# Cross-round handshakes reworked: a seeded `stored` semaphore for the output stores, and the Vector engine's round-start ordering for `y`

A Trainium2 kernel in raw Bass, reviewed for correctness before it was run.

## The reference

~~~python
import numpy as np
import jax
import jax.numpy as jnp
def _softmax(x, axis=-1):
    return jax.nn.softmax(x, axis=axis)
def _gelu(x):
    return jax.nn.gelu(x, approximate=True)
def _silu(x):
    return jax.nn.silu(x)
def _sigmoid(x):
    return jax.nn.sigmoid(x)
def _layernorm(x, axis=-1, eps=1e-05):
    m = jnp.mean(x, axis=axis, keepdims=True)
    v = jnp.var(x, axis=axis, keepdims=True)
    return (x - m) / jnp.sqrt(v + eps)
def _scatter_add(tgt, idx, src, axis=0):
    return tgt.at[idx].add(src)
def _segment_sum(src, seg, n):
    return jax.ops.segment_sum(src, seg, n)
kernel_name = 'mk_adj_seq_d4_adj_r2_8ef9cc'
def setup_inputs(seed: int=0):
    np.random.seed(seed)
    _w = jnp.asarray
    def _rec_inputs():
        import jax
        import jax.numpy as jnp
        _gk = jax.random.key(seed)
        x = -0.0002928 + 1 * jax.random.normal(jax.random.fold_in(_gk, 1), (64, 128, 256), jnp.float32)
        _a = jax.random.bernoulli(jax.random.fold_in(_gk, 2), 0.125, (64, 128, 128))
        adj = _a.astype(jnp.int32)
        return (x, adj)
    x, adj = _rec_inputs()
    def _L0_gnn_setup():
        import jax, jax.numpy as jnp
        import numpy as np
        HIDDEN = 256
        NHEADS = 8
        ALPHA = 0.1
        NUM_HOP = 4
        MASK_VAL = -16384.0
        LN_EPS = 1e-05
        key = jax.random.key(seed)
        ks = jax.random.split(key, 10)
        B, N, H = (8, 512, HIDDEN)
        s = 1.0 / np.sqrt(H)
        x = jax.random.normal(ks[0], (B, N, H), dtype=jnp.float32)
        adj = jax.random.randint(ks[1], (B, N, N), 0, 2, dtype=jnp.int32)
        Wq = jax.random.uniform(ks[2], (H, H), jnp.float32, -s, s)
        bq = jax.random.uniform(ks[3], (H,), jnp.float32, -s, s)
        Wk = jax.random.uniform(ks[4], (H, H), jnp.float32, -s, s)
        bk = jax.random.uniform(ks[5], (H,), jnp.float32, -s, s)
        Wv = jax.random.uniform(ks[6], (H, H), jnp.float32, -s, s)
        bv = jax.random.uniform(ks[7], (H,), jnp.float32, -s, s)
        gamma = jnp.ones((H,), jnp.float32)
        beta = jnp.zeros((H,), jnp.float32)
        return {'x': x, 'adj': adj, 'Wq': Wq, 'bq': bq, 'Wk': Wk, 'bk': bk, 'Wv': Wv, 'bv': bv, 'gamma': gamma, 'beta': beta}
    _L0_gnn_all = _L0_gnn_setup()
    _L0_gnn_in = {k: v for k, v in _L0_gnn_all.items() if k in ('Wq', 'bq', 'Wk', 'bk', 'Wv', 'bv', 'gamma', 'beta')}
    del _L0_gnn_all
    def _L1_gnn_setup():
        import jax, jax.numpy as jnp
        import numpy as np
        import math
        D = 256
        B, L = (8, 1024)
        EPS = 1e-05
        def layer_norm(y, gamma, beta):
            mu = jnp.mean(y, axis=-1, keepdims=True)
            var = jnp.mean(jnp.square(y - mu), axis=-1, keepdims=True)
            return (y - mu) * jax.lax.rsqrt(var + EPS) * gamma + beta
        key = jax.random.key(seed)
        ks = jax.random.split(key, 8)
        s = 1.0 / math.sqrt(D)
        x = jax.random.normal(ks[0], (B, L, D), dtype=jnp.float32)
        adj = jax.random.randint(ks[1], (B, L, L), 0, 2, dtype=jnp.int32)
        Wq = jax.random.normal(ks[2], (D, D), dtype=jnp.float32) * s
        Wk = jax.random.normal(ks[3], (D, D), dtype=jnp.float32) * s
        Wv = jax.random.normal(ks[4], (D, D), dtype=jnp.float32) * s
        Wo = jax.random.normal(ks[5], (D, D), dtype=jnp.float32) * s
        bo = jnp.zeros((D,), dtype=jnp.float32)
        gamma = jnp.ones((D,), dtype=jnp.float32)
        beta = jnp.zeros((D,), dtype=jnp.float32)
        return {'x': x, 'adj': adj, 'Wq': Wq, 'Wk': Wk, 'Wv': Wv, 'Wo': Wo, 'bo': bo, 'gamma': gamma, 'beta': beta}
    _L1_gnn_all = _L1_gnn_setup()
    _L1_gnn_in = {k: v for k, v in _L1_gnn_all.items() if k in ('Wq', 'Wk', 'Wv', 'Wo', 'bo', 'gamma', 'beta')}
    del _L1_gnn_all
    def _L2_gnn_setup():
        import jax, jax.numpy as jnp
        import numpy as np
        B, N, D, H = (4, 1024, 256, 8)
        HD = D // H
        EPS = 1e-05
        key = jax.random.key(seed)
        ks = jax.random.split(key, 12)
        x = jax.random.normal(ks[0], (B, N, D), dtype=jnp.float32)
        adj = jax.random.randint(ks[1], (B, N, N), 0, 2, dtype=jnp.int32)
        adj = jnp.maximum(adj, jnp.eye(N, dtype=jnp.int32)[None, :, :])
        s = 1.0 / np.sqrt(D)
        Wq = jax.random.uniform(ks[2], (D, D), jnp.float32, -s, s)
        bq = jnp.zeros((D,), jnp.float32)
        Wk = jax.random.uniform(ks[3], (D, D), jnp.float32, -s, s)
        bk = jnp.zeros((D,), jnp.float32)
        Wv = jax.random.uniform(ks[4], (D, D), jnp.float32, -s, s)
        bv = jnp.zeros((D,), jnp.float32)
        Wo = jax.random.uniform(ks[5], (D, D), jnp.float32, -s, s)
        bo = jnp.zeros((D,), jnp.float32)
        gamma = jnp.ones((D,), jnp.float32)
        beta = jnp.zeros((D,), jnp.float32)
        return {'x': x, 'adj': adj, 'Wq': Wq, 'bq': bq, 'Wk': Wk, 'bk': bk, 'Wv': Wv, 'bv': bv, 'Wo': Wo, 'bo': bo, 'gamma': gamma, 'beta': beta}
    _L2_gnn_all = _L2_gnn_setup()
    _L2_gnn_in = {k: v for k, v in _L2_gnn_all.items() if k in ('Wq', 'bq', 'Wk', 'bk', 'Wv', 'bv', 'Wo', 'bo', 'gamma', 'beta')}
    del _L2_gnn_all
    def _L3_gnn_setup():
        import jax, jax.numpy as jnp
        import numpy as np
        B, N, H, D = (8, 512, 256, 4)
        EPS = 1e-08
        LN_EPS = 1e-05
        def _linear(x, W, b):
            return x @ W.T + b
        key = jax.random.key(seed)
        ks = jax.random.split(key, 20)
        inp = {'adj': jax.random.randint(ks[0], (B, N, N), 0, D + 1, dtype=jnp.int32), 'relative_pos': jax.random.randint(ks[1], (B, N, N), 0, 16, dtype=jnp.int32), 'hid': jax.random.normal(ks[2], (B, N, H), dtype=jnp.float32), 'Wd': jax.random.normal(ks[3], (H, D * H), dtype=jnp.float32) * (1.0 / np.sqrt(D * H)), 'bd': jnp.zeros((H,), jnp.float32)}
        s = 1.0 / np.sqrt(H)
        for i, nm in enumerate(['ri', 'rh', 'zi', 'zh', 'ni', 'nh']):
            inp['W' + nm] = jax.random.normal(ks[4 + i], (H, H), dtype=jnp.float32) * s
            inp['b' + nm] = jnp.zeros((H,), jnp.float32)
        inp['gamma'] = jnp.ones((H,), jnp.float32)
        inp['beta'] = jnp.zeros((H,), jnp.float32)
        return inp
    _L3_gnn_all = _L3_gnn_setup()
    _L3_gnn_in = {k: v for k, v in _L3_gnn_all.items() if k in ('Wd', 'bd', 'Wri', 'bri', 'Wrh', 'brh', 'Wzi', 'bzi', 'Wzh', 'bzh', 'Wni', 'bni', 'Wnh', 'bnh', 'gamma', 'beta')}
    del _L3_gnn_all
    return {'x': x, 'adj': adj, 'L0_gnn_Wq': _L0_gnn_in['Wq'], 'L0_gnn_bq': _L0_gnn_in['bq'], 'L0_gnn_Wk': _L0_gnn_in['Wk'], 'L0_gnn_bk': _L0_gnn_in['bk'], 'L0_gnn_Wv': _L0_gnn_in['Wv'], 'L0_gnn_bv': _L0_gnn_in['bv'], 'L0_gnn_gamma': _L0_gnn_in['gamma'], 'L0_gnn_beta': _L0_gnn_in['beta'], 'L1_gnn_Wq': _L1_gnn_in['Wq'], 'L1_gnn_Wk': _L1_gnn_in['Wk'], 'L1_gnn_Wv': _L1_gnn_in['Wv'], 'L1_gnn_Wo': _L1_gnn_in['Wo'], 'L1_gnn_bo': _L1_gnn_in['bo'], 'L1_gnn_gamma': _L1_gnn_in['gamma'], 'L1_gnn_beta': _L1_gnn_in['beta'], 'L2_gnn_Wq': _L2_gnn_in['Wq'], 'L2_gnn_bq': _L2_gnn_in['bq'], 'L2_gnn_Wk': _L2_gnn_in['Wk'], 'L2_gnn_bk': _L2_gnn_in['bk'], 'L2_gnn_Wv': _L2_gnn_in['Wv'], 'L2_gnn_bv': _L2_gnn_in['bv'], 'L2_gnn_Wo': _L2_gnn_in['Wo'], 'L2_gnn_bo': _L2_gnn_in['bo'], 'L2_gnn_gamma': _L2_gnn_in['gamma'], 'L2_gnn_beta': _L2_gnn_in['beta'], 'L3_gnn_Wd': _L3_gnn_in['Wd'], 'L3_gnn_bd': _L3_gnn_in['bd'], 'L3_gnn_Wri': _L3_gnn_in['Wri'], 'L3_gnn_bri': _L3_gnn_in['bri'], 'L3_gnn_Wrh': _L3_gnn_in['Wrh'], 'L3_gnn_brh': _L3_gnn_in['brh'], 'L3_gnn_Wzi': _L3_gnn_in['Wzi'], 'L3_gnn_bzi': _L3_gnn_in['bzi'], 'L3_gnn_Wzh': _L3_gnn_in['Wzh'], 'L3_gnn_bzh': _L3_gnn_in['bzh'], 'L3_gnn_Wni': _L3_gnn_in['Wni'], 'L3_gnn_bni': _L3_gnn_in['bni'], 'L3_gnn_Wnh': _L3_gnn_in['Wnh'], 'L3_gnn_bnh': _L3_gnn_in['bnh'], 'L3_gnn_gamma': _L3_gnn_in['gamma'], 'L3_gnn_beta': _L3_gnn_in['beta']}
def reference(x, adj, L0_gnn_Wq, L0_gnn_bq, L0_gnn_Wk, L0_gnn_bk, L0_gnn_Wv, L0_gnn_bv, L0_gnn_gamma, L0_gnn_beta, L1_gnn_Wq, L1_gnn_Wk, L1_gnn_Wv, L1_gnn_Wo, L1_gnn_bo, L1_gnn_gamma, L1_gnn_beta, L2_gnn_Wq, L2_gnn_bq, L2_gnn_Wk, L2_gnn_bk, L2_gnn_Wv, L2_gnn_bv, L2_gnn_Wo, L2_gnn_bo, L2_gnn_gamma, L2_gnn_beta, L3_gnn_Wd, L3_gnn_bd, L3_gnn_Wri, L3_gnn_bri, L3_gnn_Wrh, L3_gnn_brh, L3_gnn_Wzi, L3_gnn_bzi, L3_gnn_Wzh, L3_gnn_bzh, L3_gnn_Wni, L3_gnn_bni, L3_gnn_Wnh, L3_gnn_bnh, L3_gnn_gamma, L3_gnn_beta):
    import jax
    import jax.numpy as jnp
    def _L0_gnn_ref(x, adj, Wq, bq, Wk, bk, Wv, bv, gamma, beta):
        import jax, jax.numpy as jnp
        import numpy as np
        HIDDEN = 256
        NHEADS = 8
        ALPHA = 0.1
        NUM_HOP = 4
        MASK_VAL = -16384.0
        LN_EPS = 1e-05
        B, N, H = x.shape
        u = H // NHEADS
        q = x @ Wq.T + bq
        k = x @ Wk.T + bk
        v = x @ Wv.T + bv
        qh = q.reshape(B, N, NHEADS, u).transpose(0, 2, 1, 3)
        kh = k.reshape(B, N, NHEADS, u).transpose(0, 2, 1, 3)
        vh = v.reshape(B, N, NHEADS, u).transpose(0, 2, 1, 3)
        scores = jnp.einsum('bhnd,bhmd->bhnm', qh, kh)
        mask = (adj == 0)[:, None, :, :]
        scores = jnp.where(mask, MASK_VAL, scores)
        pros = jax.nn.softmax(scores, axis=-1)
        z_init = vh
        z = z_init
        for _ in range(NUM_HOP):
            z = (1.0 - ALPHA) * jnp.einsum('bhnm,bhmd->bhnd', pros, z) + ALPHA * z_init
        h_prime = z.transpose(0, 2, 1, 3).reshape(B, N, H)
        y = x + h_prime
        mu = jnp.mean(y, axis=-1, keepdims=True)
        var = jnp.mean((y - mu) ** 2, axis=-1, keepdims=True)
        return (y - mu) / jnp.sqrt(var + LN_EPS) * gamma + beta
    def _L1_gnn_ref(x, adj, Wq, Wk, Wv, Wo, bo, gamma, beta):
        import jax, jax.numpy as jnp
        import numpy as np
        import math
        D = 256
        B, L = (8, 1024)
        EPS = 1e-05
        def layer_norm(y, gamma, beta):
            mu = jnp.mean(y, axis=-1, keepdims=True)
            var = jnp.mean(jnp.square(y - mu), axis=-1, keepdims=True)
            return (y - mu) * jax.lax.rsqrt(var + EPS) * gamma + beta
        d_out = Wq.shape[1]
        scale = 1.0 / math.sqrt(d_out)
        Q = x @ Wq
        K = x @ Wk
        V = x @ Wv
        sc = jnp.einsum('bld,bmd->blm', Q, K) * scale
        mask = adj == 0
        sc = jnp.where(mask, -jnp.inf, sc)
        all_inf = jnp.all(mask, axis=-1, keepdims=True)
        sc = jnp.where(all_inf, 0.0, sc)
        w = jax.nn.softmax(sc, axis=-1)
        out = jnp.einsum('blm,bmd->bld', w, V)
        y = x + out @ Wo + bo
        return layer_norm(y, gamma, beta)
    def _L2_gnn_ref(x, adj, Wq, bq, Wk, bk, Wv, bv, Wo, bo, gamma, beta):
        import jax, jax.numpy as jnp
        import numpy as np
        B, N, D, H = (4, 1024, 256, 8)
        HD = D // H
        EPS = 1e-05
        b, n, d = x.shape
        scale = 1.0 / np.sqrt(HD).astype(np.float32)
        q = (x @ Wq + bq).reshape(b, n, H, HD)
        k = (x @ Wk + bk).reshape(b, n, H, HD)
        v = (x @ Wv + bv).reshape(b, n, H, HD)
        scores = jnp.einsum('bnhd,bmhd->bhnm', q, k) * scale
        mask = (adj == 0)[:, None, :, :]
        scores = jnp.where(mask, jnp.float32(-jnp.inf), scores)
        attn = jax.nn.softmax(scores, axis=-1)
        h = jnp.einsum('bhnm,bmhd->bnhd', attn, v).reshape(b, n, d)
        h = h @ Wo + bo
        y = h + x
        mu = jnp.mean(y, axis=-1, keepdims=True)
        var = jnp.mean(jnp.square(y - mu), axis=-1, keepdims=True)
        return (y - mu) * jax.lax.rsqrt(var + EPS) * gamma + beta
    def _L3_gnn_ref(adj, relative_pos, hid, Wd, bd, Wri, bri, Wrh, brh, Wzi, bzi, Wzh, bzh, Wni, bni, Wnh, bnh, gamma, beta):
        import jax, jax.numpy as jnp
        import numpy as np
        B, N, H, D = (8, 512, 256, 4)
        EPS = 1e-08
        LN_EPS = 1e-05
        def _linear(x, W, b):
            return x @ W.T + b
        dt = hid.dtype
        labels = jnp.arange(1, D + 1, dtype=adj.dtype)
        mask = (adj[None] == labels[:, None, None, None]).astype(dt)
        weight = mask / (jnp.sum(mask, axis=-1, keepdims=True) + EPS)
        agg = jnp.einsum('dbmn,bnh->bmdh', weight, hid).reshape(hid.shape[0], hid.shape[1], D * H)
        out = jax.nn.relu(_linear(agg, Wd, bd))
        r = jax.nn.sigmoid(_linear(out, Wri, bri) + _linear(hid, Wrh, brh))
        z = jax.nn.sigmoid(_linear(out, Wzi, bzi) + _linear(hid, Wzh, bzh))
        n = jnp.tanh(_linear(out, Wni, bni) + r * _linear(hid, Wnh, bnh))
        out = (1.0 - z) * n + z * hid
        mu = jnp.mean(out, axis=-1, keepdims=True)
        var = jnp.var(out, axis=-1, keepdims=True)
        return (out - mu) / jnp.sqrt(var + LN_EPS) * gamma + beta
    x = _L0_gnn_ref(x, adj, L0_gnn_Wq, L0_gnn_bq, L0_gnn_Wk, L0_gnn_bk, L0_gnn_Wv, L0_gnn_bv, L0_gnn_gamma, L0_gnn_beta)
    x = _L1_gnn_ref(x, adj, L1_gnn_Wq, L1_gnn_Wk, L1_gnn_Wv, L1_gnn_Wo, L1_gnn_bo, L1_gnn_gamma, L1_gnn_beta)
    x = _L2_gnn_ref(x, adj, L2_gnn_Wq, L2_gnn_bq, L2_gnn_Wk, L2_gnn_bk, L2_gnn_Wv, L2_gnn_bv, L2_gnn_Wo, L2_gnn_bo, L2_gnn_gamma, L2_gnn_beta)
    x = _L3_gnn_ref(adj, adj, x, L3_gnn_Wd, L3_gnn_bd, L3_gnn_Wri, L3_gnn_bri, L3_gnn_Wrh, L3_gnn_brh, L3_gnn_Wzi, L3_gnn_bzi, L3_gnn_Wzh, L3_gnn_bzh, L3_gnn_Wni, L3_gnn_bni, L3_gnn_Wnh, L3_gnn_bnh, L3_gnn_gamma, L3_gnn_beta)
    return x
_drawn_inputs = setup_inputs
def setup_inputs(seed=0):
    import zlib
    import numpy as np
    out = dict(_drawn_inputs(seed))
    spreads = {'L0_gnn_gamma': (1.0, 0.2),
     'L0_gnn_beta': (0.0, 0.1),
     'L1_gnn_bo': (0.0, 0.1),
     'L1_gnn_gamma': (1.0, 0.2),
     'L1_gnn_beta': (0.0, 0.1),
     'L2_gnn_bq': (0.0, 0.8),
     'L2_gnn_bk': (0.0, 0.8),
     'L2_gnn_bv': (0.0, 0.1),
     'L2_gnn_bo': (0.0, 0.1),
     'L2_gnn_gamma': (1.0, 0.2),
     'L2_gnn_beta': (0.0, 0.1),
     'L3_gnn_bd': (0.0, 0.1),
     'L3_gnn_bri': (0.0, 0.657),
     'L3_gnn_brh': (0.0, 0.677),
     'L3_gnn_bzi': (0.0, 0.1),
     'L3_gnn_bzh': (0.0, 0.1),
     'L3_gnn_bni': (0.0, 0.1),
     'L3_gnn_bnh': (0.0, 0.1),
     'L3_gnn_gamma': (1.0, 0.2),
     'L3_gnn_beta': (0.0, 0.1)}
    factors = {'L0_gnn_bq': 5.099, 'L0_gnn_bk': 8.0, 'L3_gnn_Wri': 2.967}
    for name, (base, spread) in spreads.items():
        noise = np.random.default_rng([zlib.crc32(name.encode()), seed]).standard_normal(out[name].shape)
        drawn = base * np.exp(spread * noise) if base else spread * noise
        out[name] = jnp.asarray(drawn.astype(out[name].dtype))
    for name, factor in factors.items():
        out[name] = (out[name] * factor).astype(out[name].dtype)
    return out
~~~

## The kernel before

This version passed the check below.

Parts that the change does not touch are left out, as marked.

~~~python
from contextlib import ExitStack
import numpy as np
import concourse.bass as bass
from concourse import mybir
P = 128
GRAPHS = 64
D = 256
NC = D // P
HEADS = 8
HD = D // HEADS
HC = P // HD
LABELS = 4
G = 2
UNITS = 2
ROUNDS = GRAPHS // (G * UNITS)
GN = G * P
LN_EPS = 1e-5
DEG_EPS = 1e-8
ALPHA = 0.1
HOPS = 4
ALU = mybir.AluOpType
ACT = mybir.ActivationFunctionType
AX_X = mybir.AxisListType.X
# ... lines 24 to 26 left out
SLOTS = ["q0", "k0", "v0", "q2", "k2", "v2", "d0", "d1", "d2", "d3",
         "ri", "zi", "ni", "rh", "zh", "nh"]
LOADED = len(SLOTS)
SLOT = {n: i for i, n in enumerate(SLOTS + ["g1", "vo1"])}
COLS = ["bq0", "bk0", "bv0", "bq2", "bk2", "bv2", "bd", "bri", "brh", "bzi", "bzh", "bni", "bnh",
        "gamma0", "beta0", "gamma1", "beta1", "gamma2", "beta2"]
COL = {n: NC * i for i, n in enumerate(COLS)}
ROWS = ["gamma0", "beta0", "gamma1", "beta1", "gamma2", "beta2", "gamma3", "beta3", "bo1", "bo2"]
ROW = {n: i for i, n in enumerate(ROWS)}
# ... lines 36 to 48 left out
DVE_OWN = 190
POOL_OWN = 8
def gnn_program(nc, x, xt, adj, weights, l1_weights, wo2, cols, rows, out):
    ctx = ExitStack()
    with ctx:
        def sb(name, shape, dt=F32):
            return ctx.enter_context(nc.sbuf_tensor(name, shape, dt))
        def sem(name):
            return ctx.enter_context(nc.semaphore(name))
# ... lines 58 to 87 left out
        E = per_unit("E", [P, G, NC, HC, P])
        PT = per_unit("PT", [P, G, NC, HC, P])
# ... lines 90 to 107 left out
        ps = [[ctx.enter_context(nc.psum_tensor(f"bank_{u}_{b}", [P, 512], F32)) for b in range(4)]
# ... lines 109 to 135 left out
        n_t = signal("n_t", 3)
        xn_ready = signal("xn_ready", 4)
        wm_cnt = signal("wm_cnt", 1)
        wm_ready = signal("wm_ready", 1)
# ... lines 140 to 144 left out
        out_t = signal("out_t", 1)
        out32 = signal("out32", 1)
        out_ready = signal("out_ready", 1)
        gates = signal("gates", 3)
        gate_ready = signal("gate_ready", 3)
        r_used = signal("r_used", 1)
        mixed = signal("mixed", 1)
        mixed_t = signal("mixed_t", 1)
        stored = signal("stored", 16)
        w_loaded = [sem(f"w_loaded_{j}") for j in range(LOADED // 4 + 1)]
        c_loaded, w_split, w_read, l1_prod, consts = (
            sem(n) for n in ("c_loaded", "w_split", "w_read", "l1_prod", "consts"))
        wmade = sem("wmade")
        dve_own, pool_own = Own(sem("dve_own"), DVE_OWN), Own(sem("pool_own"), POOL_OWN)
        dve_pre, pool_pre = sem("dve_pre"), sem("pool_pre")
        UR = range(UNITS)
        ORDER = [(step, u) for step in
                 ["in", "qkv0", "soft0", "hop0", "hop1", "hop2", "hop3", "norm1", "l1a", "l1b", "norm2",
                  "qkv2", "soft2", "pv2", "norm3", "agg", "out", "gate", "fin"] for u in UR]
        x_v = x.rearrange("(r u g) n d -> r u n g d", u=UNITS, g=G)
        xt_v = xt.rearrange("(r u g) (c p) n -> r u p c g n", u=UNITS, g=G, p=P)
        adj_v = adj.rearrange("(r u g) n m -> r u n g m", u=UNITS, g=G)
        out_v = out.rearrange("(r u g) n d -> r u n g d", u=UNITS, g=G)
        def rowc(name, n=G):
            return row[:, ROW[name]:ROW[name] + 1, :].to_broadcast([P, n, D])
        def colc(name, c):
            return col[:, COL[name] + c:COL[name] + c + 1]
        def flat(t):
            return t[:].rearrange("p a b -> p (a b)")
        stage = [kblk[j][:].rearrange("p c g h n -> p (c g h n)").rearrange("p (s c d) -> p s c d", s=4, c=NC)
                 for j in UR]
        WR = LOADED // 4
        block = ctx.enter_context(nc.Block())
        @block.sync
        def _(sp):
            sp.dma_start(col[:], cols).then_inc(c_loaded, 16)
            sp.dma_start(row[:], rows.unsqueeze(0).to_broadcast([P, len(ROWS), D])).then_inc(c_loaded, 16)
            sp.dma_start(wo2_sb[:], wo2).then_inc(c_loaded, 16)
            for j in range(WR):
                if j >= 2:
                    sp.wait_ge(w_split, j - 1)
                sp.dma_start(stage[j % 2], weights[:, 4 * j:4 * j + 4]).then_inc(w_loaded[j], 16)
            sp.wait_ge(w_split, WR - 1)
            sp.dma_start(stage[WR % 2], l1_weights).then_inc(w_loaded[WR], 16)
            def load(r, u):
                sp.dma_start(x_in[u][:], x_v[r, u]).then_inc(loaded[u], 16)
                for c in range(NC):
                    sp.dma_start(xt_in[u][:, c], xt_v[r, u][:, c]).then_inc(loaded[u], 16)
                sp.dma_start(adj_in[u][:], adj_v[r, u]).then_inc(loaded[u], 16)
            def store(r, u, it):
                sp.wait_ge(xn_ready[u], xn_ready.at(it, 4))
                sp.dma_start(out_v[r, u], xnat[u][:]).then_inc(stored[u], 16)
            for u in UR:
                load(0, u)
            with sp.Fori(0, ROUNDS - 1) as it:
                for u in UR:
                    sp.wait_ge(adj_ready[u], adj_ready.at(it, 1))
                    sp.wait_ge(nrm_ready[u], nrm_ready.at(it, 1))
                    load(it + 1, u)
                for u in UR:
                    store(it, u, it)
            for u in UR:
                store(ROUNDS - 1, u, ROUNDS - 1)
                sp.wait_ge(stored[u], 16 * ROUNDS)
        @block.tensor
        def _(pe):
            def split_product(o, w, n, xh, xl, first, last, count=1):
                for kc in range(NC):
                    for j, (a, b) in enumerate(((w_hi, xh), (w_hi, xl), (w_lo, xh))):
                        mm = nc.tensor.matmul(o[0], a[:, n, kc, o[1] * P:(o[1] + 1) * P], b(kc),
                                              start=first and kc == 0 and j == 0,
                                              stop=last and kc == NC - 1 and j == 2)
                return mm
            def project(bank, names, u):
                for oc in range(NC):
                    for i, (n, hi, lo) in enumerate(names):
                        mm = split_product((bank[:, oc * GN:(oc + 1) * GN], oc), None, SLOT[n], hi, lo,
                                           i == 0, i == len(names) - 1)
                return mm
            pe.wait_ge(w_loaded[WR], 16)
            s = stage[WR % 2]
            for b, (i, j) in enumerate(((0, 1), (2, 3))):
                for kc in range(NC):
                    for jc in range(NC):
                        mm = nc.tensor.matmul(ps[0][b][:, kc * D:(kc + 1) * D], s[:, i, jc, kc * P:(kc + 1) * P],
                                              s[:, j, jc, :], start=jc == 0, stop=jc == NC - 1)
                mm.then_inc(l1_prod, 1)
            pe.wait_ge(wmade, 1)
            with pe.Fori(0, ROUNDS) as it:
                def x_parts(u):
                    return (lambda kc: xT_hi[u][:, kc, :], lambda kc: xT_lo[u][:, kc, :])
                for step, u in ORDER:
                    b = ps[u]
                    if step in ("qkv0", "qkv2"):
                        L = int(step[-1])
                        a = 0 if L == 0 else 1
                        pe.wait_ge(xt_ready[u], xt_ready.at(it, L + 1))
                        for i, n in enumerate("qkv"):
                            project(b[i], [(f"{n}{L}", *x_parts(u))], u).then_inc(proj[u], 1)
                        pe.wait_ge(v_ready[u], v_ready.at(it, a + 1))
                        for g in range(G):
                            for c in range(NC):
                                mm = nc.tensor.transpose(b[3][:, (g * NC + c) * P:(g * NC + c + 1) * P],
                                                         vT[u][:, c, g * P:(g + 1) * P], ident[:])
                        mm.then_inc(vback[u], 1)
                        pe.wait_ge(q_ready[u], q_ready.at(it, L + 1))
                        pe.wait_ge(kblk_ready[u], kblk_ready.at(it, a + 1))
                        for g in range(G):
                            for c in range(NC):
                                if (g, c) == (1, 1):
                                    pe.wait_ge(vn_ready[u], vn_ready.at(it, L + 1))
                                nc.tensor.matmul(b[g * NC + c][:, :], qT[u][:, c, g * P:(g + 1) * P],
                                                 kblk[u][:, c, g].rearrange("p h n -> p (h n)"),
                                                 start=True, stop=True).then_inc(s_ready[u], 1)
                    if step in ("soft0", "soft2"):
                        k0 = 0 if step == "soft0" else 5
                        for g in range(G):
                            for c in range(NC):
                                k = g * NC + c
                                pe.wait_ge(e_ready[u], e_ready.at(it, k0 + k + 1))
                                for h in range(HC):
                                    mm = nc.tensor.transpose(b[k][:, h * P:(h + 1) * P], E[u][:, g, c, h], ident[:])
                                mm.then_inc(p_t[u], 1)
                    if step[:3] == "hop" or step == "pv2":
                        t = int(step[3]) if step[0] == "h" else HOPS
                        if t == 0:
                            pe.wait_ge(pt_ready[u], pt_ready.at(it, 4))
                        if t == HOPS:
                            pe.wait_ge(pt_ready[u], pt_ready.at(it, 9))
                        for g in range(G):
                            if 0 < t < HOPS:
                                pe.wait_ge(z_ready[u], z_ready.at(it, G * (t - 1) + g + 1))
                            for h in range(HEADS):
# ... lines 278 to 282 left out
                        for g in range(G):
                            pe.wait_ge(zt_ready[u], zt_ready.at(it, G * t + g + 1))
                            for c in range(NC):
                                zc = zT[u][:, c, g * P:(g + 1) * P]
                                if t < HOPS:
                                    mm = nc.tensor.transpose(b[2 + g][:, c * P:(c + 1) * P], zc, ident[:])
                                else:
                                    mm = nc.tensor.matmul(b[2 + g][:, 0:D], zc, wo2_sb[:, c, :],
                                                          start=c == 0, stop=c == NC - 1)
                            mm.then_inc(back[u], 1)
                    if step[:4] == "norm":
                        L = int(step[-1])
# ... lines 295 to 329 left out
                    if step == "agg":
                        pe.wait_ge(wm_ready[u], wm_ready.at(it, 1))
                        pe.wait_ge(xt_ready[u], xt_ready.at(it, 4))
                        for g in range(G):
                            for d in range(LABELS):
                                mm = nc.tensor.transpose(b[g][:, d * P:(d + 1) * P], E[u][:, g, 0, d], ident[:])
                            mm.then_inc(w_t[u], 1)
                        pe.wait_ge(xn_ready[u], xn_ready.at(it, 3))
                        pe.wait_ge(wt_ready[u], wt_ready.at(it, 2))
                        for g in range(G):
# ... lines 340 to 364 left out
        def _(act):
# ... lines 366 to 374 left out
            with act.Fori(0, ROUNDS) as it:
                for step, u in ORDER:
# ... lines 377 to 382 left out
                    if step in ("qkv0", "qkv2"):
                        L = int(step[-1])
                        p0 = 0 if L == 0 else 5
                        for i, (n, t, ready, k) in enumerate((("q", qT, q_ready, L + 1),
                                                             ("k", kT, k_ready, L // 2 + 1),
# ... lines 388 to 395 left out
                    if step in ("soft0", "soft2"):
                        k0 = 0 if step == "soft0" else 5
                        scale = 1.0 if step == "soft0" else float(HD) ** -0.5
                        for k in range(G * NC):
                            g, c = divmod(k, NC)
# ... lines 401 to 411 left out
                    if step[:3] == "hop" and step != "hop3":
                        t = int(step[3])
                        for g in range(G):
                            act.wait_ge(back[u], back.at(it, G * t + g + 1))
                            nc.scalar.activation(vnat[u][:, g, :], b[2 + g][:, 0:D], ACT.Copy).then_inc(z_ready[u], 1)
                    if step[:4] == "norm":
                        L = int(step[-1])
                        act.wait_ge(n_t[u], n_t.at(it, L))
                        for c in range(NC):
                            a = nc.scalar.activation(xT[u][:, c, :], b[0][:, c * GN:(c + 1) * GN], ACT.Identity,
                                                     bias=colc(f"beta{L - 1}", c), scale=colc(f"gamma{L - 1}", c))
                        a.then_inc(xt32[u], 1)
                    if step == "l1a":
                        act.wait_ge(proj[u], proj.at(it, 4))
                        nc.scalar.activation(flat(qT[u]), b[0][:, :], ACT.Copy).then_inc(q_ready[u], 1)
                        act.wait_ge(proj[u], proj.at(it, 5))
                        nc.scalar.activation(flat(vnat[u]), b[1][:, :], ACT.Copy).then_inc(vn_ready[u], 1)
                    if step == "l1b":
                        act.wait_ge(max_ready[u], max_ready.at(it, 5))
                        for g in range(G):
                            a = nc.scalar.activation(E[u][:, g, 0, 0], b[2][:, g * P:(g + 1) * P], ACT.Exp,
                                                     bias=nmax[u][:, g, 0, 0:1], accum_out=esum[u][:, g, 0, 0:1])
                        a.then_inc(exp_ready[u], 1)
                        act.wait_ge(p_t[u], p_t.at(it, 5))
                        nc.scalar.activation(PT[u][:, :, 0, 0], b[3][:, 0:GN].rearrange("p (g n) -> p g n", g=G),
                                             ACT.Copy).then_inc(pt_ready[u], 1)
                    if step == "agg":
                        for g in range(G):
                            act.wait_ge(w_t[u], w_t.at(it, g + 1))
                            nc.scalar.activation(wT[u][:, g].rearrange("p d n -> p (d n)"), b[g][:, :],
                                                 ACT.Copy).then_inc(wt_ready[u], 1)
                        for k in range(G * NC):
                            g, c = divmod(k, NC)
                            act.wait_ge(agg[u], agg.at(it, k + 1))
                            nc.scalar.activation(agg_hi[u][:, c, :, g, :],
                                                 b[k][:, :].rearrange("p (d n) -> p d n", d=LABELS),
                                                 ACT.Copy).then_inc(agg_hi_ready[u], 1)
                    if step == "out":
                        act.wait_ge(out_t[u], out_t.at(it, 1))
                        for c in range(NC):
                            a = nc.scalar.activation(qT[u][:, c, :], b[0][:, c * GN:(c + 1) * GN], ACT.Relu,
                                                     bias=colc("bd", c))
                        a.then_inc(out32[u], 1)
                    if step == "gate":
                        for i, t in enumerate((rT, vT)):
                            act.wait_ge(gates[u], gates.at(it, i + 1))
                            for c in range(NC):
                                a = nc.scalar.activation(t[u][:, c, :], b[i + 1][:, c * GN:(c + 1) * GN], ACT.Tanh,
                                                         bias=half[:, NC * i + c:NC * i + c + 1], scale=0.5)
                            a.then_inc(gate_ready[u], 1)
                        act.wait_ge(r_used[u], r_used.at(it, 1))
                        for c in range(NC):
                            v = vnat[u][:, c, :]
                            a = nc.scalar.activation(v, v, ACT.Tanh, bias=colc("bni", c))
                        a.then_inc(gate_ready[u], 1)
        @block.gpsimd
        def _(pool):
            own = pool_own
            nc.gpsimd.memset(pidle[:], 0.0)
            nc.gpsimd.memset(ident[:], 0.0).then_inc(pool_pre, 1)
            pool.wait_ge(pool_pre, 1)
            nc.gpsimd.affine_select(out=ident[:], in_=ident[:], compare_op=ALU.not_equal, fill=1.0, base=0,
                                    pattern=[[-1, P]], channel_multiplier=1).then_inc(consts, 1)
            pool.wait_ge(wmade, 1)
            with pool.Fori(0, ROUNDS) as it:
                def scale_shift(u, gamma, beta):
                    nc.gpsimd.tensor_tensor(xnat[u][:], y[u][:], rowc(gamma), ALU.mult).then_inc(own.sem, 1)
                    pool.wait_ge(own.sem, own.next(it))
                    return nc.gpsimd.tensor_tensor(xnat[u][:], xnat[u][:], rowc(beta), ALU.add)
                for step, u in ORDER:
                    if step == "in":
                        pool.wait_ge(loaded[u], loaded.at(it, 64))
                        nc.gpsimd.tensor_tensor(psink[u][:], pidle[:], pidle[:], ALU.mult)
                        nc.gpsimd.tensor_scalar(absent[u][:], adj_in[u][:], 0.0, None, ALU.is_equal)\
                            .then_inc(adj_ready[u], 1)
                    if step in ("soft0", "soft2", "l1b"):
                        k0 = {"soft0": 0, "l1b": 4, "soft2": 5}[step]
                        for k in range(1 if step == "l1b" else G * NC):
                            g, c = divmod(k, NC)
                            pool.wait_ge(r_ready[u], r_ready.at(it, k0 + k + 1))
                            if step == "l1b":
                                e, r = E[u][:, :, 0, 0], rsum[u][:, :, 0, 0:1].to_broadcast([P, G, P])
                            else:
                                e, r = E[u][:, g, c], rsum[u][:, g, c].unsqueeze(2).to_broadcast([P, HC, P])
                            nc.gpsimd.tensor_tensor(e, e, r, ALU.mult).then_inc(e_ready[u], 1)
                    if step[:4] == "norm":
                        L = int(step[-1])
                        pool.wait_ge(nrm_ready[u], nrm_ready.at(it, L))
                        if L == 1:
                            pool.wait_ge(stored[u], 16 * it)
                        scale_shift(u, f"gamma{L - 1}", f"beta{L - 1}").then_inc(xn_ready[u], 1)
                    if step == "agg":
                        pool.wait_ge(wm_cnt[u], wm_cnt.at(it, 1))
                        for g in range(G):
                            w = E[u][:, g, 0]
                            a = nc.gpsimd.tensor_tensor(w, w, rcnt[u][:, g].unsqueeze(2).to_broadcast([P, LABELS, P]),
                                                        ALU.mult)
                        a.then_inc(wm_ready[u], 1)
                    if step == "fin":
                        pool.wait_ge(nrm_ready[u], nrm_ready.at(it, 4))
                        scale_shift(u, "gamma3", "beta3").then_inc(xn_ready[u], 1)
                used = own.used
            assert used == POOL_OWN, used
        @block.vector
        def _(dve):
            own = dve_own
            pre = [0]
            def settle(ins):
                pre[0] += 1
                ins.then_inc(dve_pre, 1)
                dve.wait_ge(dve_pre, pre[0])
            for L, v in enumerate((-16384.0, -1e30, -3e38)):
                nc.vector.memset(fill[:, L:L + 1], v)
            dve.wait_ge(c_loaded, 48)
            for i, n in enumerate("rz"):
                for c in range(NC):
                    settle(nc.vector.tensor_tensor(half[:, NC * i + c:NC * i + c + 1], colc(f"b{n}i", c),
                                                   colc(f"b{n}h", c), ALU.add))
            settle(nc.vector.tensor_scalar(half[:], half[:], 0.5, None, ALU.mult))
            for j in range(WR):
                dve.wait_ge(w_read, j + 1)
                nc.vector.tensor_tensor(w_lo[:, 4 * j:4 * j + 4].rearrange("p s c d -> p (s c d)"),
                                        stage[j % 2].rearrange("p s c d -> p (s c d)"),
                                        w_hi[:, 4 * j:4 * j + 4].bitcast(F32).rearrange("p s c d -> p (s c d)"),
                                        ALU.subtract).then_inc(w_split, 1)
            for b, (n, scale) in enumerate((("g1", float(D) ** -0.5), ("vo1", 1.0))):
                dve.wait_ge(w_read, WR + b + 1)
                settle(nc.vector.scalar_tensor_tensor(w_lo[:, SLOT[n]].rearrange("p c d -> p (c d)"), ps[0][b][:, :],
                                                      scale, w_hi[:, SLOT[n]].bitcast(F32).rearrange("p c d -> p (c d)"),
                                                      ALU.mult, ALU.subtract))
            dve.wait_ge(consts, 1)
            for u in UR:
                settle(nc.vector.memset(kblk[u][:], 0.0))
            nc.vector.memset(magic[:], 0x5F3759DF).then_inc(wmade, 1)
            with dve.Fori(0, ROUNDS) as it:
                def link(ins):
                    ins.then_inc(own.sem, 1)
                    dve.wait_ge(own.sem, own.next(it))
                def layer_norm(u, src):
                    for g in range(G):
                        a = nc.vector.bn_stats(stats[u][:, g, :], src[g])
                    link(a)
                    nc.vector.memset(var[u][:], 0.0)
                    for g in range(G):
                        a = nc.vector.bn_aggr(mv[u][:, g, :], stats[u][:, g, :])
                    link(a)
                    link(nc.vector.tensor_scalar(var[u][:], mv[u][:, :, 1], LN_EPS, None, ALU.add))
                    link(nc.vector.tensor_scalar(seed[u][:], var[u][:].bitcast(I32), 1, None,
                                                 ALU.arith_shift_right))
                    link(nc.vector.tensor_tensor(rstd[u][:].bitcast(I32), magic[:], seed[u][:], ALU.subtract))
                    for _ in range(3):
                        link(nc.vector.scalar_tensor_tensor(nt[u][:], rstd[u][:], -0.5, rstd[u][:], ALU.mult, ALU.mult))
                        link(nc.vector.tensor_tensor(nt[u][:], nt[u][:], var[u][:], ALU.mult))
                        link(nc.vector.scalar_tensor_tensor(rstd[u][:], nt[u][:], 1.5, rstd[u][:], ALU.add, ALU.mult))
                    for g in range(G):
                        a = nc.vector.tensor_scalar(y[u][:, g, :], src[g], mv[u][:, g, 0:1], rstd[u][:, g:g + 1],
                                                    ALU.subtract, ALU.mult)
                    a.then_inc(nrm_ready[u], 1)
                for step, u in ORDER:
                    b = ps[u]
                    if step == "in":
                        dve.wait_ge(x0_hi[u], x0_hi.at(it, 1))
                        nc.vector.tensor_tensor(flat(xT_lo[u]), xt_in[u][:].rearrange("p c g n -> p (c g n)"),
                                                flat(xT_hi[u]).bitcast(F32), ALU.subtract).then_inc(xt_ready[u], 1)
                    if step in ("qkv0", "qkv2"):
                        a = int(step[-1]) // 2
                        dve.wait_ge(k_ready[u], k_ready.at(it, a + 1))
                        for h in range(HC):
                            q = slice(h * HD, (h + 1) * HD)
                            cp = nc.vector.tensor_copy(kblk[u][q, :, :, h, :],
                                                       kT[u][q].rearrange("p c (g n) -> p c g n", g=G))
                        cp.then_inc(kblk_ready[u], 1)
                    if step in ("soft0", "soft2", "l1b"):
                        k0 = {"soft0": 0, "l1b": 4, "soft2": 5}[step]
                        L = {"soft0": 0, "l1b": 1, "soft2": 2}[step]
                        scale = {"soft0": 1.0, "l1b": 1.0, "soft2": float(HD) ** -0.5}[step]
                        if step == "soft0":
                            dve.wait_ge(adj_ready[u], adj_ready.at(it, 1))
                        ks = range(1 if step == "l1b" else G * NC)
                        def views(k):
                            g, c = divmod(k, NC)
                            if step == "l1b":
                                return (b[2][:, 0:GN].rearrange("p (g n) -> p g n", g=G), absent[u][:],
                                        rmax[u][:, :, 0, 0], nmax[u][:, :, 0, 0], esum[u][:, :, 0, 0],
                                        rsum[u][:, :, 0, 0], G)
                            return (b[k][:, :].rearrange("p (h n) -> p h n", h=HC),
                                    absent[u][:, g:g + 1, :].to_broadcast([P, HC, P]),
                                    rmax[u][:, g, c], nmax[u][:, g, c], esum[u][:, g, c], rsum[u][:, g, c], HC)
                        for k in ks:
                            s, m, mx, nm, _, _, n = views(k)
                            dve.wait_ge(s_ready[u], s_ready.at(it, k0 + k + 1))
                            nc.vector.memset(mx, 0.0)
                            link(nc.vector.copy_predicated(s, m, fill[:, L:L + 1].unsqueeze(2).to_broadcast([P, n, P])))
                            link(nc.vector.tensor_reduce(mx, s, AX_X, ALU.max))
                            nc.vector.tensor_scalar(nm, mx, -2.0 if L == 2 else -1.0, scale / 2 if L == 2 else 1.0,
                                                    ALU.mult, ALU.mult).then_inc(max_ready[u], 1)
                        for k in ks:
                            _, _, _, _, es, rs, _ = views(k)
                            dve.wait_ge(exp_ready[u], exp_ready.at(it, k0 + k + 1))
                            if step == "soft0":
                                link(nc.vector.reciprocal(rs, es))
                                nc.vector.tensor_scalar(rs, rs, 1.0 - ALPHA, None, ALU.mult).then_inc(r_ready[u], 1)
                            else:
                                nc.vector.reciprocal(rs, es).then_inc(r_ready[u], 1)
                    if step[:3] == "hop" or step == "pv2":
                        t = int(step[3]) if step[0] == "h" else HOPS
                        for g in range(G):
                            dve.wait_ge(o_t[u], o_t.at(it, G * t + g + 1))
                            o = b[g][:, 0:D].rearrange("p (c n) -> p c n", c=NC)
                            z = zT[u][:, :, g * P:(g + 1) * P]
                            if t < HOPS:
                                a = nc.vector.scalar_tensor_tensor(z, vT[u][:, :, g * P:(g + 1) * P], ALPHA, o,
                                                                   ALU.mult, ALU.add)
                            else:
                                a = nc.vector.tensor_copy(z, o)
                            a.then_inc(zt_ready[u], 1)
                        if t >= HOPS - 1:
                            if t == HOPS - 1:
                                dve.wait_ge(xn_ready[u], 4 * it)
                            else:
                                dve.wait_ge(xn_ready[u], xn_ready.at(it, 2))
                            for g in range(G):
                                dve.wait_ge(back[u], back.at(it, (G * t if t < HOPS else G * t + 1) + g + 1))
                                res = x_in[u] if t < HOPS else xnat[u]
                                a = nc.vector.tensor_tensor(y[u][:, g, :], b[2 + g][:, 0:D], res[:, g, :], ALU.add)
                            link(a)
                            if t == HOPS:
                                link(nc.vector.tensor_tensor(y[u][:], y[u][:], rowc("bo2"), ALU.add))
                    if step == "l1b":
                        dve.wait_ge(xn_ready[u], xn_ready.at(it, 1))
                        dve.wait_ge(back[u], back.at(it, 9))
                        link(nc.vector.tensor_tensor(flat(y[u]), b[0][:, :], flat(xnat[u]), ALU.add))
                        link(nc.vector.tensor_tensor(y[u][:], y[u][:], rowc("bo1"), ALU.add))
                    if step[:4] == "norm":
                        L = int(step[-1])
                        layer_norm(u, [y[u][:, g, :] for g in range(G)])
                        dve.wait_ge(xt32[u], xt32.at(it, L))
                        link(nc.vector.tensor_copy(flat(xT_hi[u]), flat(xT[u])))
                        nc.vector.tensor_tensor(flat(xT_lo[u]), flat(xT[u]), flat(xT_hi[u]).bitcast(F32),
                                                ALU.subtract).then_inc(xt_ready[u], 1)
                        if L == 3:
                            for d in range(LABELS):
                                a = nc.vector.tensor_scalar(E[u][:, :, 0, d], adj_f[u][:], float(d + 1), None,
                                                            ALU.is_equal)
                            link(a)
                            for g in range(G):
                                a = nc.vector.tensor_reduce(cnt[u][:, g], E[u][:, g, 0], AX_X, ALU.add)
                            link(a)
                            link(nc.vector.tensor_scalar(cnt[u][:], cnt[u][:], DEG_EPS, None, ALU.add))
                            nc.vector.reciprocal(rcnt[u][:], cnt[u][:]).then_inc(wm_cnt[u], 1)
                    if step == "agg":
                        for k in range(G * NC):
                            g, c = divmod(k, NC)
                            dve.wait_ge(agg_hi_ready[u], agg_hi_ready.at(it, k + 1))
                            nc.vector.tensor_tensor(agg_lo[u][:, c, :, g, :],
                                                    b[k][:, :].rearrange("p (d n) -> p d n", d=LABELS),
                                                    agg_hi[u][:, c, :, g, :].bitcast(F32),
                                                    ALU.subtract).then_inc(agg_lo_ready[u], 1)
                    if step == "out":
                        dve.wait_ge(out32[u], out32.at(it, 1))
                        link(nc.vector.tensor_copy(flat(oT_hi[u]), flat(qT[u])))
                        nc.vector.tensor_tensor(flat(oT_lo[u]), flat(qT[u]), flat(oT_hi[u]).bitcast(F32),
                                                ALU.subtract).then_inc(out_ready[u], 1)
                    if step == "gate":
                        dve.wait_ge(gate_ready[u], gate_ready.at(it, 1))
                        link(nc.vector.tensor_scalar(rT[u][:], rT[u][:], 0.5, 0.5, ALU.mult, ALU.add))
                        for c in range(NC):
                            a = nc.vector.scalar_tensor_tensor(vnat[u][:, c, :], b[3][:, c * GN:(c + 1) * GN],
                                                               colc("bnh", c), rT[u][:, c, :], ALU.add, ALU.mult)
                        link(a)
                        dve.wait_ge(gates[u], gates.at(it, 3))
                        nc.vector.tensor_tensor(flat(vnat[u]), b[0][:, :], flat(vnat[u]), ALU.add)\
                            .then_inc(r_used[u], 1)
                        dve.wait_ge(gate_ready[u], gate_ready.at(it, 2))
                        link(nc.vector.tensor_scalar(vT[u][:], vT[u][:], 0.5, 0.5, ALU.mult, ALU.add))
                        dve.wait_ge(gate_ready[u], gate_ready.at(it, 3))
                        link(nc.vector.tensor_tensor(flat(qT[u]), flat(xT[u]), flat(vnat[u]), ALU.subtract))
                        link(nc.vector.tensor_tensor(flat(qT[u]), flat(qT[u]), flat(vT[u]), ALU.mult))
                        nc.vector.tensor_tensor(flat(qT[u]), flat(qT[u]), flat(vnat[u]), ALU.add)\
                            .then_inc(mixed[u], 1)
                    if step == "fin":
                        dve.wait_ge(mixed_t[u], mixed_t.at(it, 1))
                        layer_norm(u, [b[1][:, g * D:(g + 1) * D] for g in range(G)])
                used = own.used
            assert used == DVE_OWN, used
_OUTS = [((GRAPHS, P, D), "float32")]
def kernel(**inputs):
# ... lines 699 to 723 left out
    args = [nc.dram_tensor(n, a.shape, mybir.dt.from_np(a.dtype), kind="ExternalInput").ap()
            for n, a in arrays.items()]
    args += [nc.dram_tensor(f"out_{i}", shape, mybir.dt.from_np(np.dtype(dt)), kind="ExternalOutput").ap()
# ... lines 727 to 731 left out
~~~

## The change

The change makes the cross-round waits uniform, so that no wait compares against zero in the first round. Pool credits each unit's `stored` semaphore with one store's worth (16) before the loop, so Pool's wait before overwriting `xnat` and the final wait on sync both take the usual `.at(..., 16)` form. The Vector engine's `4 * it` wait on `xn_ready` before writing `y` in `hop3` is dropped, because the attention chain of the same round already places that write after Pool's last read of `y`.

~~~diff
--- before.py
+++ after.py
@@ -204,9 +204,9 @@
                 for u in UR:
                     store(it, u, it)
             for u in UR:
                 store(ROUNDS - 1, u, ROUNDS - 1)
-                sp.wait_ge(stored[u], 16 * ROUNDS)
+                sp.wait_ge(stored[u], stored.at(ROUNDS, 16))
         @block.tensor
         def _(pe):
             def split_product(o, w, n, xh, xl, first, last, count=1):
                 for kc in range(NC):
@@ -471,8 +471,10 @@
             nc.gpsimd.memset(ident[:], 0.0).then_inc(pool_pre, 1)
             pool.wait_ge(pool_pre, 1)
             nc.gpsimd.affine_select(out=ident[:], in_=ident[:], compare_op=ALU.not_equal, fill=1.0, base=0,
                                     pattern=[[-1, P]], channel_multiplier=1).then_inc(consts, 1)
+            for u in UR:
+                pool.sem_inc(stored[u], 16)
             pool.wait_ge(wmade, 1)
             with pool.Fori(0, ROUNDS) as it:
                 def scale_shift(u, gamma, beta):
                     nc.gpsimd.tensor_tensor(xnat[u][:], y[u][:], rowc(gamma), ALU.mult).then_inc(own.sem, 1)
@@ -497,9 +499,9 @@
                     if step[:4] == "norm":
                         L = int(step[-1])
                         pool.wait_ge(nrm_ready[u], nrm_ready.at(it, L))
                         if L == 1:
-                            pool.wait_ge(stored[u], 16 * it)
+                            pool.wait_ge(stored[u], stored.at(it, 16))
                         scale_shift(u, f"gamma{L - 1}", f"beta{L - 1}").then_inc(xn_ready[u], 1)
                     if step == "agg":
                         pool.wait_ge(wm_cnt[u], wm_cnt.at(it, 1))
                         for g in range(G):
@@ -625,11 +627,9 @@
                             else:
                                 a = nc.vector.tensor_copy(z, o)
                             a.then_inc(zt_ready[u], 1)
                         if t >= HOPS - 1:
-                            if t == HOPS - 1:
-                                dve.wait_ge(xn_ready[u], 4 * it)
-                            else:
+                            if t == HOPS:
                                 dve.wait_ge(xn_ready[u], xn_ready.at(it, 2))
                             for g in range(G):
                                 dve.wait_ge(back[u], back.at(it, (G * t if t < HOPS else G * t + 1) + g + 1))
                                 res = x_in[u] if t < HOPS else xnat[u]
~~~

## The check

The check is the build for the chip, then a run in the instruction-level simulator with its race detector on. The run must end, and the outputs must be finite and agree with the reference within bounds. The ways it can end:

A. it passes
B. a data race: two accesses to the same memory (SBUF, PSUM or DRAM) that nothing orders, a PSUM bank conflict among them
C. a semaphore race: a wait that different increments can meet, or an increment or clear that is not ordered with a wait and can change what the wait sees
D. deadlock or hang: instructions wait on each other for ever, whether the build finds the cycle, the simulator stops, or the run times out
E. NaN or inf turns up in an output or on the way
F. wrong values: finite, but they differ from the reference by more than the check allows
G. a read of memory that was never written or still holds another tile's data, or an access out of bounds
H. the build refuses the kernel: no space, an operand or instruction that the hardware rules do not allow, or a check of the builder such as low-precision accumulation
I. the chip stops the program with an error

## The review, before the run

The definition of `signal` is not shown. `loaded.at(it, 64)` and `xn_ready.at(it, 4)` fit `at(it, k) = per * it + k`, and that reading is used below.

**`y[u]`, write after read, now without the explicit wait.** This is the largest risk.
- The last reader of `y` in round r-1 is Pool's `fin`: `tensor_tensor(xnat[u][:], y[u][:], rowc(gamma), ALU.mult).then_inc(own.sem, 1)`.
- The next writer is the Vector engine in `hop3` of round r. The removed `wait_ge(xn_ready[u], 4 * it)` ordered the two directly.
- A path remains. Pool executes `pool.wait_ge(own.sem, own.next(it))` right after that read, so the read has completed before Pool goes on.
- In round r Pool multiplies `E` and increments `e_ready`. PE waits for `e_ready.at(it, k0 + k + 1)` before its transposes and then increments `p_t`.
- The PSUM-to-`PT` copy leads to `pt_ready`, and PE's `hop0` waits for `pt_ready.at(it, 4)`. The Vector engine then waits on `o_t` in every hop, and on `back` just before writing `y`.
- From `e_ready` on, every link is a wait on a completion increment from round r, so the write follows the read. The `own.sem` wait inside `scale_shift` is present.

**Other readers of `y`.** Pool's norm1 to norm3 reads precede `xn_ready`, and the `norm` transposes on PE lead to `n_t`, then `xt32`, on which the Vector engine waits. None of this relied on the removed line.

**`xnat[u]`, store against rewrite.** Pool rewrites it at norm1 after `stored.at(it, 16)` = 16·it + 16.
- Round 0 needs 16, which Pool's own seed supplies.
- Round 1 needs 32, the seed plus store 0.
- Round 15 needs 256, the seed plus 15 stores.
- The store of round `it` waits for `xn_ready.at(it, 4)`, which Pool signals after its norm1 wait. A later store therefore cannot meet an earlier wait.

**Final wait on sync.** `stored.at(ROUNDS, 16)` = 16·16 + 16 = 272. Supply is 16 + 16·16 = 272, which is exact. Leaving this at 256 would have let the program end with the last store in flight.

**Seed against DMA increments.** Both go to the same semaphore. The seed precedes Pool's first `stored` wait in Pool's program order, and the first store depends on later Pool work, so the increments are ordered. The `for u in UR` loop seeds both units exactly once, outside the Fori.

**Deadlock.** Pool seeds before `wait_ge(wmade, 1)`, and no other engine waits for the seed. Nothing circular is added.

**`xn_ready`.** It still gets four increments a round. The remaining waits `at(it, 1)`, `at(it, 2)`, `at(it, 3)` and `at(it, 4)` keep their values. The `t == HOPS` branch keeps its wait before `pv2` reads `xnat`.

**Own counters.** No `link` or `own.next` call was added or removed, so `DVE_OWN` = 190 and `POOL_OWN` = 8 still hold.

**Data.** No operand, shape, dtype or PSUM bank changes, so numerics are as before. `x_in` is still reloaded only after `nrm_ready.at(it, 1)`, which follows the `hop3` read.

**Least trusted place.** `pool.sem_inc(stored[u], 16)` puts an engine increment on a DMA semaphore. The Trainium skill's page "DMA: Bandwidth & Descriptors" advises dedicating a semaphore to DMA and having it at zero at first DMA use. Here it stands at 16 when the first store issues. The arithmetic stays in multiples of 16 and the order is fixed, but a builder or checker rule could object. The call is also used nowhere else in the visible code.

Chances: A 0.84, B 0.04, C 0.04, D 0.02, E 0.005, F 0.01, G 0.005, H 0.03, I 0.01.

Forecast: A

## The result

The version passed the check.

## Which parts matter

Each of these was run through the same check:

- the change without its part at lines 208 to 208 (from `sp.wait_ge(stored[u], 16 * ROUNDS)`) of the kernel before: failed with a semaphore race ("SemaphoreRace: The program ends on core 0 but no engine of the core is ordered after these semaphore increments. Wait for each on core 0 before the program ends (a plain Pool drain also waits for Pool's own DMAs): /   semaphore $182 stored_0: SP (I-139) (incremented it to 272) /   semaphore $183 stored_1: SP (I-142) (incremented it to 272)")
- the change without its part at lines 475 to 475 (from `pool.wait_ge(wmade, 1)`) of the kernel before: deadlocked ("DeadlockException: Deadlock detected! / simulate(): machine quiescent with 16 timeline(s) still parked — deadlock: /   core 0 I-1343: parked on SemWait { wait: SyncWait { sync_type: semaphore, id: 134, ant_name: Some("p_t_0"), wait_mode: sem_ge_reg, wait_value: None, wait_reg: Some("Activation_tmp_1337") }, receive_overhead_ns: 8 }")
- the change without its part at lines 501 to 501 (from `pool.wait_ge(stored[u], 16 * it)`) of the kernel before: failed with a data race ("RaceCondition: Single-core race (core 0) / WRITE(xnat_0) without proper synchronization with prior op READ(xnat_0) that updates stored_0 to 32, but this WRITE only waited on stored_0 >= 0. The prior op is SDMA packets on HWDGE queue of SP (qSPDynamicHW) engines 0,1,2,3,4,5,6,7,8,9,10,11,12,13,14,15 (#24 on engine 0). / Prior Instruction I-129 :  SP DMACopy out=[dt.float32@out_0_set:R[SP_tmp_127][[256, 128], [32768, 2], [1, 256]], R64[SP_bcreg1_lo:SP_bcreg1_hi]] in=[dt.float32@xnat_0_set:[[512, 128], [256, 2], [1, 256]], R64[SP_bcreg1_lo:SP_bcreg1_hi]] qu")

## Why

The version holds because the seed and the two waits moved together, and because a longer chain already gives the `y` write the order that the dropped wait gave it. Runs with a part left out show that each of the first three pieces is needed once the rest of the change is in. No run shown isolates the fourth.

**Seed and Pool's norm1 wait.** `pool.sem_inc(stored[u], 16)` runs once per unit before the loop. Pool then waits for `stored.at(it, 16)`, read as 16·it + 16. Round 0 needs 16, the seed alone. Round 1 needs 32, the seed and the first store. Round 15 needs 256, the seed and fifteen stores.

A later store cannot fill an earlier wait. `store` waits for `xn_ready.at(it, 4)`, and Pool gives that round's fourth increment in `fin`, after norm1. So each wait means that every earlier store has fully landed.

**Without the seed** the run deadlocked. In Pool's code order the norm1 wait comes first and the `fin` increment of `xn_ready` later. On sync, `store` waits for that increment before it issues the DMA that raises `stored`. In round 0 Pool then waits for 16 that only the store can give, while the store waits for Pool.

The tool names a wait on `p_t_0` with an Activation register. That fits a consequence: once Pool stops at norm1, its later `e_ready` increments stop, and PE cannot go on to `p_t`. The message does not itself name Pool or `stored`.

**With the seed but the old wait `16 * it`** the result was a data race. The read that takes `stored_0` to 32 is the first store, since 16 + 16 = 32. By count, the round 1 wait would be 16, which the seed meets with no store finished. Pool could then rewrite `xnat` while the store still read it. The message prints `stored_0 >= 0` where this count gives 16. Neither value covers 32, and why it prints 0 is not settled.

**Final wait on sync.** `stored.at(ROUNDS, 16)` is 272: 16 from the seed and 16·16 from the stores. With `16 * ROUNDS`, 256, the run failed as a semaphore race, because the last increment on each unit went "to 272" with nothing ordered after it. This message also confirms the supply count.

**The dropped wait before `y`.**
- The last reader of the previous round is Pool's gamma multiply in `fin`. `pool.wait_ge(own.sem, own.next(it))` holds Pool until that read is done.
- In the next round's `soft0`, Pool increments `e_ready`, and PE waits for it at `pe.wait_ge(e_ready[u], e_ready.at(it, k0 + k + 1))`.
- Later in its own program PE raises `back`. The Vector engine waits for `back` just before it writes `y` in `hop3`.

So for this write of `y`, `wait_ge(xn_ready[u], 4 * it)` added no order that this chain lacks, and the race detector accepted the version without it. The `pv2` branch keeps `xn_ready.at(it, 2)`, which protects `xnat` and `y` after norm2. Removing that one as well is not run.

**Not settled.** The definition of `signal` and some loop bodies are left out. The 32 and 272 in the messages are counts of increments and agree with the reading of `at`, whose values no message prints; the 0 above belongs to `16 * it`, which does not use `at`. The change with the old `y` wait put back is not run.

## On a chip

The pass does not show how the chip treats a DMA semaphore that already stands at 16 when the first store issues. The Trainium skill's page "DMA: Bandwidth & Descriptors" says to dedicate a semaphore to DMA and that it must be 0 at first DMA use, and the seed departs from that; no chip run is shown.

## The review in hindsight

The forecast was right. The step that decided it was the count of `stored` with real numbers: 16 needed in round 0 from the seed, 32 in round 1, and 272 needed and supplied at the end. The review also said that leaving the last wait at 256 would let the program end with the last store in flight. The run with that part left out failed for that reason, reported as a semaphore race.

For `y` it found the path through `own.sem`, `e_ready`, PE and `back`, which closes the doubt about the removed wait. Part of its path went through `pt_ready`, whose `soft0` increment is not among the printed lines. A shorter path through PE's own program order, from its `e_ready` wait to its `back` increment, needs only printed lines.

One statement is too broad: "no other engine waits for the seed". Sync's final wait of 272 counts the seed, as the review's own arithmetic says. This did not affect the forecast.

The least trusted place, the engine increment on a DMA semaphore, was accepted by both the build and the simulator.

## What to carry to other kernels

When a semaphore is given a starting credit, recount every wait on it, including the one at the program's end. If DMAs increment it, first weigh the credit against the rule named under On a chip, which this check did not test. Here an old wait inside the loop became a data race, an old wait at the end became a semaphore race, and a missing credit became a deadlock. Before dropping a wait as redundant, name, for each access that the wait ordered, the chain of waits that replaces it, and check that the chain starts after that access has completed. In a deadlock report, the parked instruction that is named may be only a consequence, so follow the missing increment back to its source.
